# A change to a kernel

A Trainium2 kernel in raw Bass. Each change is traced through the code before it is run; then its result is given, and at the end why.

## The inputs

From the reference program:

~~~python
kernel_name = 'mk_xattn_seq_d2_seqx_r4_06a0a1'
~~~

The reference program's inputs, by name, type and shape:

~~~text
x: float32 [8, 100, 512]
ctx_2048: float32 [8, 361, 512]
mask_BxS2_bf1: bool [8, 361]
L0_xattn_ln1_scale: float32 [512]
L0_xattn_ln1_offset: float32 [512]
L0_xattn_wq1: float32 [512, 2048]
L0_xattn_bq1: float32 [2048]
L0_xattn_wk1: float32 [512, 2048]
L0_xattn_bk1: float32 [2048]
L0_xattn_wv1: float32 [512, 2048]
L0_xattn_bv1: float32 [2048]
L0_xattn_wo1: float32 [2048, 512]
L0_xattn_bo1: float32 [512]
L0_xattn_bias_k1: float32 [1, 1, 16, 128]
L0_xattn_bias_v1: float32 [1, 1, 16, 128]
L0_xattn_ln2_scale: float32 [512]
L0_xattn_ln2_offset: float32 [512]
L0_xattn_wq2: float32 [512, 2048]
L0_xattn_bq2: float32 [2048]
L0_xattn_wk2: float32 [512, 2048]
L0_xattn_bk2: float32 [2048]
L0_xattn_wv2: float32 [512, 2048]
L0_xattn_bv2: float32 [2048]
L0_xattn_wo2: float32 [2048, 512]
L0_xattn_bo2: float32 [512]
L0_xattn_bias_k2: float32 [1, 1, 16, 128]
L0_xattn_bias_v2: float32 [1, 1, 16, 128]
L0_xattn_ln_mlp_scale: float32 [512]
L0_xattn_ln_mlp_offset: float32 [512]
L0_xattn_w_fc1: float32 [512, 2048]
L0_xattn_b_fc1: float32 [2048]
L0_xattn_w_fc2: float32 [2048, 512]
L0_xattn_b_fc2: float32 [512]
L1_xattn_ln1_w: float32 [512]
L1_xattn_ln1_b: float32 [512]
L1_xattn_q_w: float32 [512, 512]
L1_xattn_q_b: float32 [512]
L1_xattn_k_w: float32 [512, 512]
L1_xattn_k_b: float32 [512]
L1_xattn_v_w: float32 [512, 512]
L1_xattn_v_b: float32 [512]
L1_xattn_cproj_w: float32 [512, 512]
L1_xattn_cproj_b: float32 [512]
L1_xattn_ln2_w: float32 [512]
L1_xattn_ln2_b: float32 [512]
L1_xattn_fc_w: float32 [512, 2048]
L1_xattn_fc_b: float32 [2048]
L1_xattn_proj_w: float32 [2048, 512]
L1_xattn_proj_b: float32 [512]
~~~

## The kernel

This version passes the check below. Parts that the changes do not touch are left out, as marked.

~~~python
import itertools
from contextlib import ExitStack
import concourse.bass as bass
from concourse import mybir
ALU = mybir.AluOpType
ACT = mybir.ActivationFunctionType
F32 = mybir.dt.float32
F32R = mybir.dt.float32r
U8 = mybir.dt.uint8
P = 128
BATCH, LQ, LK, D = 8, 100, 361, 512
NB = BATCH // 2
ROWS = NB * LQ
LT = LK + 1
DC = D // P
TC = 3
TK = [P, P, LT - 2 * P]
PW = TC * P
HEADS = 16
HG = 4
HD1 = 32
FF = 16
# ... lines 23 to 26 left out
GN = 16
NU = GN * 16
NTAIL = 11
LAG = 3
PB = 3
STAGE = 3
MS = 4
MB = 3
NF = 2 * FF
NS = 2 * 16
NU1 = NS * HG
NAT, TRA = TC * D, DC * LT
CTXW = 3072
HALF_T = TRA // 2
# ... lines 41 to 54 left out
def stage_of(G):
    return (G // HG) % 2, (G // HG) // 2
def tails(n):
    G, u = divmod(n, 16)
# ... lines 59 to 66 left out
        elif u in (5, 6):
# ... lines 68 to 86 left out
def mlp_norm_at(m, F, u):
    return MLP_NORM[m].get(F - u)
T_MLP = [270, 350]
T_ATT1 = 304
def job_list():
# ... lines 92 to 100 stand in the diff
                add(16 * G + 11 + h // 2, "q", G + 1, h)
                add(16 * G + 13 + h, "k", G + 1, h)
            if G + 1 < GN:
                add(16 * G + 14 + h, "v", G, h)
# ... lines 105 to 113 left out
    for f in range(1, NF):
        if f + 2 <= NF - 1:
            add(T_MLP[0] + f - 1, "a", f + 2)
# ... lines 117 to 127 stand in the diff
        add(T_MLP[1] + f - 1, "b", F + f)
    return [(due, key) for due, _, key in sorted(jobs)]
JOBS = job_list()
JOB = {key: j for j, (_, key) in enumerate(JOBS)}
IN_W1 = {("a", 1): 0, ("b", 0): 1, ("a", 2): 2, **{("1c", 1, j): j for j in range(4)}}
# ... lines 133 to 140 stand in the diff
    G, k = divmod(un, 16)
    return 16 * G + (7 + k if k < 12 else 19)
def natural_load_step(un):
# ... lines 144 to 151 left out
for i_ in range(2, 4 * GN):
# ... lines 153 to 158 stand in the diff
    col = column_table()
    norms = [("L0_xattn_ln1_scale", "L0_xattn_ln1_offset"), ("L0_xattn_ln2_scale", "L0_xattn_ln2_offset"),
             ("L0_xattn_ln_mlp_scale", "L0_xattn_ln_mlp_offset"), ("L1_xattn_ln1_w", "L1_xattn_ln1_b"),
             ("L1_xattn_ln2_w", "L1_xattn_ln2_b")]
# ... lines 163 to 169 stand in the diff
        def sb(name, shape, dt, at=None, skip=0):
# ... lines 171 to 183 left out
        qT = sb("qT", [P, 2, HG * ROWS], F32R)
        hT0 = sb("hT", [P, 2, DC * ROWS], F32R)
        xT = sb("xT", [P, 2, DC * ROWS], F32)
        kring = sb("kring", [P, HG, 2, D], F32R)
        mring = sb("mring", [P, MS, 2, D], F32R)
        stage = sb("stage", [P, STAGE, D], F32)
        ctxT = sb("ctxT", [P, 2, 2, TRA], F32R)
# ... lines 191 to 202 left out
        stat = sb("stat", [P, 16], F32)
        nmax, denom, rden, eps = stat[:, 0:4], stat[:, 4:8], stat[:, 8:12], stat[:, 12:13]
        ctxT_raw = sb("ctxT_raw", [P, 2, 2, TRA], F32, place["ctxT"])
        ctxN_raw = sb("ctxN_raw", [P, DC, 2, PW], F32, place["ctxN"])
        hT1 = sb("hT1", [P, 2, DC * ROWS], F32R, place["qT"])
        HT = [hT0, hT1]
# ... lines 209 to 219 left out
        q3 = sb("q3", [3 * HD1, 2, HG, 4 * LQ], F32R, place["U"])
        k3 = sb("k3", [3 * HD1, 2, HG, LT], F32R, place["U"], 12800)
        v1 = sb("v1", [P, 2, 2, TC * D], F32R, place["U"], 25600)
# ... lines 223 to 229 stand in the diff
        V_BANK = [5, 6, 7, 5]
        O_LAST = [5, 6, 7, 4]
        ACC = [2, 3, 4, 7]
# ... lines 233 to 237 left out
        def sem(name):
            return ctx.enter_context(nc.semaphore(name))
        S.cols_in = sem("cols_in")
        S.ident_cleared = sem("ident_cleared")
        S.ident_ready = sem("ident_ready")
        S.mean_ready = sem("mean_ready")
        S.prob_cleared = sem("prob_cleared")
        S.extra_a = sem("extra_a")
        S.extra_ready = sem("extra_ready")
        S.eps_ready = sem("eps_ready")
        S.w_hi = sem("w_hi")
        S.wb_hi = sem("wb_hi")
        S.w_ready = sem("w_ready")
        S.q_mm = sem("q_mm")
        S.k_mm = sem("k_mm")
        S.s_mm = sem("s_mm")
        S.t_mm = sem("t_mm")
        S.u_mm = sem("u_mm")
        S.v_mm = sem("v_mm")
        S.o_mm = sem("o_mm")
        S.q_hi = sem("q_hi")
        S.q_lo = sem("q_lo")
        S.k_hi = sem("k_hi")
        S.k_lo = sem("k_lo")
        S.k_col = sem("k_col")
        S.nm_ready = sem("nm_ready")
        S.exp_ready = sem("exp_ready")
        S.rden_ready = sem("rden_ready")
        S.p_ready = sem("p_ready")
        S.pt_hi = sem("pt_hi")
        S.pt_lo = sem("pt_lo")
        S.p0_copied = sem("p0_copied")
        S.u_hi = sem("u_hi")
        S.u_lo = sem("u_lo")
        S.v_tmp = sem("v_tmp")
        S.v_hi = sem("v_hi")
        S.v_lo = sem("v_lo")
        S.x_add = sem("x_add")
        S.ln_sum = sem("ln_sum")
        S.ln_mean = sem("ln_mean")
        S.ln_cent = sem("ln_cent")
        S.ln_sq = sem("ln_sq")
        S.ln_ss = sem("ln_ss")
        S.ln_var = sem("ln_var")
        S.ln_std = sem("ln_std")
        S.ln_rstd = sem("ln_rstd")
        S.ln_cs = sem("ln_cs")
        S.ln_y = sem("ln_y")
        S.ln_hi = sem("ln_hi")
        S.ln_lo = sem("ln_lo")
        S.up_mm = sem("up_mm")
        S.dn_mm = sem("dn_mm")
        S.m_mm = sem("m_mm")
        S.m_gelu = sem("m_gelu")
        S.m_hi = sem("m_hi")
        S.m_lo = sem("m_lo")
        S.m_add = sem("m_add")
        S.q1_mm = sem("q1_mm")
        S.q1_hi = sem("q1_hi")
        S.q1_lo = sem("q1_lo")
        S.p1_cleared = sem("p1_cleared")
        S.mask_a = sem("mask_a")
        S.mask_ready = sem("mask_ready")
        S.k1_mm = sem("k1_mm")
        S.k1_hi = sem("k1_hi")
        S.k1_lo = sem("k1_lo")
        S.v1_mm = sem("v1_mm")
        S.v1_hi = sem("v1_hi")
        S.v1_lo = sem("v1_lo")
        S.s1_mm = sem("s1_mm")
        S.nm1_ready = sem("nm1_ready")
        S.exp1_ready = sem("exp1_ready")
        S.rden1_ready = sem("rden1_ready")
        S.p1_ready = sem("p1_ready")
        S.p1_act = sem("p1_act")
        S.t1_mm = sem("t1_mm")
        S.pt1_hi = sem("pt1_hi")
        S.pt1_lo = sem("pt1_lo")
        S.a_mm = sem("a_mm")
# ... lines 317 to 323 stand in the diff
        S.k1w_hi = sem("k1w_hi")
        S.k1w_lo = sem("k1w_lo")
        S.v1w_in = sem("v1w_in")
        S.v1w_hi = sem("v1w_hi")
        S.v1w_lo = sem("v1w_lo")
        S.c_mm = sem("c_mm")
        S.c_add = sem("c_add")
        S.cT_hi = sem("cT_hi")
# ... lines 332 to 340 stand in the diff
        S.qs_out = [sem(f"qs_out{k}") for k in range(2)]
        S.qm_in = [sem(f"qm_in{k}") for k in range(2)]
        S.out_saved = [sem(f"out_saved{k}") for k in range(2)]
        def f32(ap):
            return ap.bitcast(F32)
        def two(t):
            return [t[:, p_] for p_ in range(2)]
        def place_of(key):
            if key in IN_W1:
                return two(w1[:, IN_W1[key]])
            if key[0] == "k":
                return two(kring[:, key[2]])
            return two(mring[:, M_AT[key] % MS])
        def w_cols(key, c):
            return [w[:, c * P:(c + 1) * P] for w in place_of(key)]
        def released(key):
            kind = key[0]
            if kind == "q":
                return S.q_mm, HG * key[1] + key[2] + 1
            if kind == "v":
                return S.v_mm, HG * key[1] + key[2] + 1
            if kind == "o":
                return S.o_mm, DC * key[1] + DC
            if kind == "a":
                return S.up_mm, key[1] + 1
            if kind == "b":
                return S.dn_mm, key[1] + 1
            if kind == "1q":
                return S.q1_mm, 4 + key[1] + 1
            return S.c_mm, DC
# ... lines 371 to 377 left out
        def hT_c(hT, p_, c):
            return hT[:, p_, c * ROWS:(c + 1) * ROWS]
# ... lines 380 to 393 left out
        def head_col(name, G, h):
            layer = stage_of(G)[1]
            k = col[f"L0_xattn_{name}{layer + 1}"] + HG * (G % HG) + h
            return cols[:, k:k + 1]
        def col_c(name, c):
# ... lines 399 to 410 stand in the diff
            if li < 6:
# ... lines 412 to 414 left out
            return S.c_add, DC * (li - 7)
# ... lines 416 to 422 stand in the diff
            if Q < 4:
                return Q % 2, 32 * (Q // 2)
# ... lines 425 to 430 stand in the diff
        S_CPROJ = NS // 2 + BEHIND + 1
# ... lines 432 to 454 left out
        def _(sp):
            loaded = [0]
            def load_jobs(upto):
                for j in range(loaded[0], min(upto, len(JOBS))):
                    if j >= STAGE:
# ... lines 460 to 474 stand in the diff
                if un >= DC:
                    sp.wait_ge(S.u_mm, un - DC + 1)
                sp.dma_start(ctxN_raw[:, c, 1, :], T["ctx"][stage_of(G)[0] * NB + b, :, c * PW:(c + 1) * PW])\
# ... lines 478 to 485 left out
            def save_q(Q):
                half, j = divmod(Q, 4)
# ... lines 488 to 506 left out
            def load_k(s):
# ... lines 508 to 510 left out
                else:
                    sp.wait_ge(S.o_mm, DC * GN)
# ... lines 513 to 535 stand in the diff
                sp.wait_ge(S.up_mm, 3)
                sp.wait_ge(S.dn_mm, 1)
                for j in range(4):
                    sp.dma_start(w1_raw[:, j, 1, :], T["1v"][j]).then_inc(S.v1w_in, 16)
            def load_keys_weight():
                sp.wait_ge(S.k_mm, NU)
                for j in range(4):
                    sp.dma_start(kring_raw[:, j, 1, :], T["1k"][j]).then_inc(S.k1w_in, 16)
            def load_mask(b):
                if b < 2:
                    sp.wait_ge(S.v_tmp, HG * GN)
                else:
                    sp.wait_ge(S.mask_ready, b - 1)
                sp.dma_start(mask_u8[0:LQ, b % 2, 0:LK], T["mask"][b:b + 1, :].broadcast_to([LQ, LK]))\
                    .then_inc(S.mask_in[b % 2], 16)
# ... lines 551 to 557 stand in the diff
            load_jobs(STAGE)
            load_jobs(STAGE + 2)
            load_ctxT(1)
            load_jobs(len([key for due, key in JOBS if due < 0]))
            for c in range(DC):
                load_ctxN(c)
# ... lines 564 to 569 stand in the diff
                    if un >= DC:
                        load_ctxN(un)
                if n % 4 == 3 and 0 <= n // 4 - 1 < 4 * GN:
# ... lines 573 to 593 left out
            load_q(1)
# ... lines 595 to 602 stand in the diff
                    load_ctxT(4 * GN + s // 4 + 2)
                if s % 4 == 2 and s // 4 + 2 < BATCH:
                    load_mask(s // 4 + 2)
                if s - 1 - S_Q1 in range(4):
# ... lines 607 to 616 stand in the diff
                    save_out(0, F - FF)
            load_jobs(len(JOBS))
# ... lines 619 to 623 left out
        def _(pool):
# ... lines 625 to 628 left out
            def place_free(key):
                kind = key[0]
# ... lines 631 to 637 left out
                elif M_AT[key] >= MS:
                    pool.wait_ge(*released(IN_M[M_AT[key] - MS]))
            def split(j):
                key = JOBS[j][1]
                src = stage[:, j % STAGE, :]
# ... lines 643 to 649 stand in the diff
                    pool.wait_ge(S.w_hi, POOL_HIGH[j])
                nc.gpsimd.tensor_tensor(lo, src, f32(hi), ALU.subtract).then_inc(S.w_ready, 1)
            def convert_mask(b):
                if b < 2:
                    pool.wait_ge(S.v_lo, HG * GN)
# ... lines 655 to 658 left out
                nc.gpsimd.tensor_scalar(mask, mask_u8[0:LQ, b % 2, 0:LK], 1.0, 1.0, ALU.mult, ALU.mult)\
# ... lines 660 to 675 stand in the diff
                if lnb_free(li):
                    pool.wait_ge(*lnb_free(li))
                dst = lnb[:, 0, :]
                nc.gpsimd.tensor_tensor(dst, x_c(half, 0), x_c(half, 1), ALU.add).then_inc(S.ln_sum, 1)
                for c in (2, 3):
                    pool.wait_ge(S.ln_sum, 3 * li + c - 4)
                    nc.gpsimd.tensor_tensor(dst, dst, x_c(half, c), ALU.add).then_inc(S.ln_sum, 1)
            def norm_square_sum(li):
# ... lines 684 to 687 left out
                for c in (2, 3):
                    pool.wait_ge(S.ln_sq, DC * li + c + 1)
                    pool.wait_ge(S.ln_ss, 3 * li + c - 4)
                    nc.gpsimd.tensor_tensor(dst, dst, ln_q[k][:, c, :], ALU.add).then_inc(S.ln_ss, 1)
            def norm_scale(li):
                k = norm_buffer(li)
                pool.wait_ge(S.ln_rstd, 2 * li + 2)
                for c in range(DC):
                    y = ln_c[k][:, c, :]
# ... lines 697 to 703 stand in the diff
            extra += [(s7 + 0.3, 0, norm_sum, 7), (s7 + 2.9, 0, norm_square_sum, 7), (s7 + 6.6, 0, norm_scale, 7),
                      (s8 + 0.95, 0, norm_sum, 8),
                      (s8 + 4.6, 0, norm_square_sum, 8), (s8 + 8.6, 0, norm_scale, 8)]
# ... lines 707 to 714 left out
        def _(pe):
            def split_mms(dst, parts_l, parts_r, first, last):
                order = [(0, 0), (0, 1), (1, 0)]
                for k, (a, b) in enumerate(order):
                    mm = pe.matmul(dst, parts_l[a], parts_r[b], start=first and k == 0,
                                   stop=last and k == len(order) - 1)
                return mm
            def tile_ready(key):
                pe.wait_ge(S.w_ready, JOB[key] + 1)
            def norm_ready(li):
# ... lines 725 to 732 stand in the diff
                for c in range(DC):
                    pe.wait_ge(S.ln_sq, c + 1)
                    mm = pe.matmul(bank[T_BANK][:, 0:ROWS], mean_w[:], ln_q[0][:, c, :], start=c == 0, stop=c == DC - 1)
                mm.then_inc(S.ln_var, 1)
            def norm_mean(li):
                pe.wait_ge(S.ln_sum, 3 * li)
                if li <= 4:
                    pe.wait_ge(S.q_lo, HG * HG * li)
# ... lines 741 to 748 left out
            def queries(G, h):
# ... lines 750 to 765 stand in the diff
                G, b, h = n // 16, n % 16 // HG, n % HG
                i = n // HG
                key = ("k", G, h)
                if b == 0:
                    tile_ready(key)
                if n >= 2:
                    pe.wait_ge(S.k_lo, n - 1)
                for c in range(DC):
                    if h == 0 and c % 2 == 0:
                        pe.wait_ge(S.cT_hi, 2 * i + c // 2 + 1)
                        pe.wait_ge(S.cT_lo, 2 * i + c // 2 + 1)
                    mm = split_mms(bank[n % 2][:, 0:LT], w_cols(key, c), ctxT_c(i, c), c == 0, c == DC - 1)
                mm.then_inc(S.k_mm, 1)
# ... lines 779 to 791 left out
            def turn(n):
# ... lines 793 to 795 left out
                for t in range(TC):
                    mm = pe.transpose(bank[T_BANK][:, t * LQ:(t + 1) * LQ], prob[0:LQ, n % PB, t * P:(t + 1) * P],
                                      ident[0:LQ, 0:LQ])
                mm.then_inc(S.t_mm, 1)
            def value_sums(G, k):
                un = 16 * G + k
# ... lines 802 to 805 left out
                pe.wait_ge(S.cN_hi, un + 1)
# ... lines 807 to 812 stand in the diff
                    K = TK[t]
                    mm = split_mms(bank[U_BANK[c % 2]][:, 0:ROWS],
                                   [ctxN[0:K, c, p_, t * P:(t + 1) * P] for p_ in range(2)],
                                   [pT[0:K, b % 2, p_, t * ROWS:(t + 1) * ROWS] for p_ in range(2)],
                                   t == 0, t == TC - 1)
                mm.then_inc(S.u_mm, 1)
            def values(G, h):
# ... lines 820 to 830 left out
                for c in range(DC):
                    mm = split_mms(bank[V_BANK[h]][:, 0:ROWS], w_cols(key, c), [u_head(p_, c, h) for p_ in range(2)],
                                   c == 0, c == DC - 1)
                mm.then_inc(S.v_mm, 1)
            def project(G, c):
                for h in range(HG):
# ... lines 837 to 849 left out
                    mm = split_mms(o_bank(G, c)[:, 0:ROWS], w_cols(key, c), [v_out(p_, h) for p_ in range(2)],
                                   h == 0, h == HG - 1)
                mm.then_inc(S.o_mm, 1)
            def up(f):
# ... lines 854 to 861 left out
                elif f == 2:
                    pe.wait_ge(S.x_add, DC * GN - 2)
                elif f == NF + 2:
                    pe.wait_ge(S.v1_lo, BATCH * TC)
                else:
                    pe.wait_ge(S.m_gelu, f - MB + 1)
# ... lines 868 to 874 stand in the diff
                mm.then_inc(S.up_mm, 1)
            def down(f):
# ... lines 877 to 880 left out
                if f == 0:
                    pe.wait_ge(S.nm_ready, NU)
# ... lines 883 to 888 left out
                for c in range(DC):
                    mm = split_mms(bank[ACC[c]][:, 0:ROWS], w_cols(key, c), gelu_parts(f),
# ... lines 891 to 894 left out
            def queries1(Q):
                half, j = divmod(Q, 4)
# ... lines 897 to 904 left out
                for c in range(DC):
                    mm = split_mms(q1_bank(Q), w_cols(key, c), [hT_c(hT0, 0, c), hT_c(hT0, 1, c)], c == 0, c == DC - 1)
                mm.then_inc(S.q1_mm, 1)
            def values1(b, t, chunks):
                i = 4 * GN + b
                if chunks[0] == 0:
# ... lines 911 to 914 left out
                    elif b == 0:
# ... lines 916 to 923 stand in the diff
                if c == DC - 1:
                    mm.then_inc(S.v1_mm, 1)
            def keys1(s, chunks):
                b, j = divmod(s, 4)
                i = 4 * GN + b
                if chunks[0] == 0:
                    if b == 0:
# ... lines 931 to 938 stand in the diff
                        pe.wait_ge(S.k1_lo, s)
                for c in chunks:
                    w = [kring[:, j, p_, c * P:(c + 1) * P] for p_ in range(2)]
                    mm = split_mms(bank[K1_BANK][:, 0:LT], w, ctxT_c(i, c), c == 0, c == DC - 1)
                if c == DC - 1:
                    mm.then_inc(S.k1_mm, 1)
# ... lines 945 to 968 left out
            def value_sums1(s, t):
# ... lines 970 to 978 left out
                mm = split_mms(bank[A1_BANK][:, 0:ROWS],
# ... lines 980 to 984 left out
            def project1(half, c):
                if c == 0:
                    for j in range(4):
                        tile_ready(("1c", half, j))
                    pe.wait_ge(S.at_in, (half + 1) * 16 * 64)
                    if half == 0:
                        pe.wait_ge(S.q1_lo, 8)
                    else:
                        pe.wait_ge(S.y_lo, NS)
                else:
# ... lines 995 to 1011 stand in the diff
                if LAG <= n < NU + LAG:
                    turn(n - LAG)
                if n == NU + 4:
# ... lines 1015 to 1084 left out
        def _(act):
            def high(dst, src, bias=0.0):
                return nc.scalar.activation(dst, src, ACT.Identity, bias=bias)
# ... lines 1088 to 1092 left out
            def norm_scale(li, chunks=range(DC)):
                k = norm_buffer(li)
                for c in chunks:
                    act.wait_ge(S.ln_sq, DC * li + c + 1)
                    nc.scalar.activation(ln_c[k][:, c, :], ln_c[k][:, c, :], ACT.Identity,
                                         scale=col_c(norm_cols(li)[0], c)).then_inc(S.ln_cs, 1)
# ... lines 1099 to 1102 left out
            def norm_high(li, chunks=range(DC)):
                k = norm_buffer(li)
                for c in chunks:
                    act.wait_ge(S.ln_y, DC * li + c + 1)
# ... lines 1107 to 1116 stand in the diff
                r, h = divmod(n, HG)
                act.wait_ge(S.t_mm, n + 1)
                high(p_rows(pT[:, r % 2, 0, :], h), turned(bank[T_BANK])).then_inc(S.pt_hi, 1)
                if h == 0 and r >= 2:
                    act.wait_ge(S.p0_in[(r - 2) % NB], 16 * ((r - 2) // NB + 1))
                high(p0_row[0:1, r % 2, h * LQ:(h + 1) * LQ], bank[T_BANK][0:1, 0:LQ]).then_inc(S.p0_copied, 1)
# ... lines 1123 to 1135 left out
            def gelu_high(f):
                bias, _, gelu = mlp[f // NF]
                act.wait_ge(S.up_mm, f + 1)
                if f == 0:
                    act.wait_ge(S.u_mm, NU)
                elif f == NF:
                    act.wait_ge(S.a_mm, NS - 4)
# ... lines 1143 to 1146 left out
                nc.scalar.activation(g, up_bank(f), gelu, bias=col_c(bias, f % FF))\
# ... lines 1148 to 1158 stand in the diff
                if Q == 0:
                    act.wait_ge(S.ln_lo, DC * 7)
# ... lines 1161 to 1185 left out
                nc.scalar.activation(x, x, ACT.Identity, scale=rden[0:LQ, k:k + 1]).then_inc(S.p1_act, 1)
# ... lines 1187 to 1193 stand in the diff
            def value_weight_high(j):
                act.wait_ge(S.v1w_in, 64)
                high(w1[:, j, 0, :], w1_raw[:, j, 1, :]).then_inc(S.v1w_hi, 1)
            def key_weight_high(j):
                act.wait_ge(S.k1w_in, 64)
                high(kring[:, j, 0, :], kring_raw[:, j, 1, :]).then_inc(S.k1w_hi, 1)
            def context_high(i, halves=(0, 1)):
                act.wait_ge(S.ctxT_in[i % 2], 16 * (i // 2 + 1))
                for k in halves:
                    a = slice(k * HALF_T, (k + 1) * HALF_T)
                    high(ctxT[:, i % 2, 0, a], ctxT_raw[:, i % 2, 1, a]).then_inc(S.cT_hi, 1)
            def natural_high(un):
                c = un % DC
# ... lines 1207 to 1220 stand in the diff
                if 1 <= n <= NU:
                    exponent(n - 1)
                if n == NU + 4:
# ... lines 1224 to 1247 left out
                if norm_at(n, VAR_STEP):
                    norm_scale(norm_at(n, VAR_STEP))
                if norm_at(n, 10):
# ... lines 1251 to 1256 stand in the diff
                        key1_high(0)
# ... lines 1258 to 1276 stand in the diff
                query1_high(Q)
# ... lines 1278 to 1323 left out
        def _(dve):
            def low(dst, src, bias, hi):
                return nc.vector.scalar_tensor_tensor(out=dst, in0=src, scalar=bias, in1=f32(hi),
                                                      op0=ALU.add, op1=ALU.subtract)
# ... lines 1328 to 1352 left out
            def norm_square_sum(li):
# ... lines 1354 to 1356 left out
                nc.vector.tensor_tensor(dst, ln_q[k][:, 0, :], ln_q[k][:, 1, :], ALU.add).then_inc(S.ln_ss, 1)
                for c in (2, 3):
                    dve.wait_ge(S.ln_sq, DC * li + c + 1)
                    dve.wait_ge(S.ln_ss, 3 * li + c - 4)
                    nc.vector.tensor_tensor(dst, dst, ln_q[k][:, c, :], ALU.add).then_inc(S.ln_ss, 1)
            def norm_rstd(li, parts=(0, 1)):
                dve.wait_ge(S.ln_std, li + 1)
# ... lines 1364 to 1373 stand in the diff
            def norm_low(li, chunks=range(DC)):
                k = norm_buffer(li)
                for c in chunks:
                    dve.wait_ge(S.ln_hi, DC * li + c + 1)
                    low(hT_c(HT[k], 1, c), ln_c[k][:, c, :], col_c(norm_cols(li)[1], c), hT_c(HT[k], 0, c))\
                        .then_inc(S.ln_lo, 1)
# ... lines 1380 to 1386 stand in the diff
                dve.wait_ge(S.k_hi, n + 1)
                nc.vector.tensor_scalar(kT[:, n % 2, :, 0], f32(extra_k[:, layer, HG * (G % HG) + h, :]), 1.0, None,
                                        ALU.mult).then_inc(S.k_col, 1)
                low(kT[:, n % 2, 1, 1:LT], bank[n % 2][:, 1:LT], head_col("bk", G, h), kT[:, n % 2, 0, 1:LT])\
                    .then_inc(S.k_lo, 1)
# ... lines 1392 to 1501 left out
            def context_low(i, k):
                a = slice(k * HALF_T, (k + 1) * HALF_T)
                dve.wait_ge(S.cT_hi, 2 * i + k + 1)
                rest(ctxT[:, i % 2, 1, a], ctxT_raw[:, i % 2, 1, a], ctxT[:, i % 2, 0, a]).then_inc(S.cT_lo, 1)
            def natural_low(un):
                c = un % DC
                dve.wait_ge(S.cN_hi, un + 1)
                rest(ctxN[:, c, 1, :], ctxN_raw[:, c, 1, :], ctxN[:, c, 0, :]).then_inc(S.cN_lo, 1)
# ... lines 1510 to 1523 stand in the diff
                nc.vector.tensor_copy(extra_k[:, layer, :, 0], cols[:, bk:bk + HEADS]).then_inc(S.extra_a, 1)
                dve.wait_ge(S.extra_a, 1 + layer)
                nc.vector.tensor_tensor(extra_k[:, layer, :, 1], cols[:, bk:bk + HEADS],
# ... lines 1527 to 1539 stand in the diff
                if 1 <= n <= NU:
                    normalise(n - 1)
                if n == NU + 4:
# ... lines 1543 to 1587 left out
            def mlp_steps(m):
                for F in range(NF):
# ... lines 1590 to 1605 left out
                    if mlp_norm_at(m, F, 3):
                        norm_centre(mlp_norm_at(m, F, 3))
                    if mlp_norm_at(m, F, 4):
# ... lines 1609 to 1621 stand in the diff
                query1_low(Q)
# ... lines 1623 to 1707 left out
~~~

## The check

Each version is built for the chip and then run in the instruction-level simulator with its race detector on. The run must end, and the outputs must be finite and agree with the reference within bounds. A version can fail by a data race, a semaphore race, a deadlock, NaN or inf, wrong values, a read of memory that it has not written, or a refusal by the build. The simulator fills memory that was never written with NaN and refuses most reads of bytes that still belong to an earlier tile. The race detector takes semaphore waits and drains, with what follows from them, as order. Queue order serves between TensorE's matmuls and transposes, except in the row-tile case below; on another engine it does not order a compute instruction's write after an earlier compute instruction's read, whatever the distance. It also counts as data races, when nothing orders them, two engines on one PSUM bank and 32-partition quadrant, reads included; two matmuls from different row tiles of one tiling mode into one bank and quadrant; and two Pool instructions in which different Q7 cores both read or both write the same 16 partitions, the cores being counted from each operand's start partition. A wait on an engine's compute instruction covers its earlier compute instructions. Most reads of SBUF or PSUM bytes last written under another tensor's name are refused, padding included.

## Change 1, to the kernel above

~~~diff
--- before.py
+++ after.py
@@ -92,9 +92,8 @@
     jobs = []
     def add(due, *key):
         jobs.append((due, len(jobs), key))
-    for h in range(HG):
-        add(-1, "k", 0, h)
-        add(-1, "q", 0, h)
+    for kind, h in (("k", 0), ("k", 1), ("q", 0), ("k", 2), ("k", 3), ("q", 1), ("q", 2), ("q", 3)):
+        add(-1, kind, 0, h)
     for G in range(GN):
         for h in range(HG):
             if G + 1 < GN:
@@ -117,11 +116,11 @@
         add(T_MLP[0] + f - 1, "b", f)
     for j in range(4):
         add(T_MLP[0] + NF - 2 + j // 2, "1q", j)
-        add(T_ATT1 + 14, "1c", 0, j)
-        add(T_ATT1 + 30, "1c", 1, j)
+        add(T_ATT1 + 12 + j, "1c", 0, j)
+        add(T_ATT1 + 29 + j // 2, "1c", 1, j)
     F = NF
-    for t in (("a", F), ("a", F + 1), ("b", F), ("a", F + 2)):
-        add(T_ATT1 + 20, *t)
+    for k, t in enumerate((("a", F), ("a", F + 1), ("b", F), ("a", F + 2))):
+        add(T_ATT1 + 20 + k, *t)
     for f in range(1, NF):
         if f + 2 < NF:
             add(T_MLP[1] + f - 1, "a", F + f + 2)
@@ -133,8 +132,9 @@
 IN_M = [key for _, key in JOBS if key not in IN_W1 and key[0] != "k"]
 M_AT = {key: i for i, key in enumerate(IN_M)}
 def by_scalar(key):
-    return key[0] == "b" and key[1] % NF > 0
+    return key[0] == "b" and key[1] % NF > 0 or key[0] == "a" and key[1] % NF > 2
 POOL_HIGH = list(itertools.accumulate(not by_scalar(key) for _, key in JOBS))
+SCALAR_HIGH = list(itertools.accumulate(by_scalar(key) for _, key in JOBS))
 def jobs_due(step):
     return sum(due <= step for due, _ in JOBS)
 def sum_step(un):
@@ -153,6 +153,7 @@
     for k_ in range(2):
         CONTEXT_HIGH.setdefault(4 * (i_ - 1) + [1 + k_, 1, 1, 1][(i_ - 1) % 4], []).append((i_, k_))
         CONTEXT_LOW.setdefault(4 * (i_ - 1) + [3, 3, 1 + k_, 1 + k_][(i_ - 1) % 4], []).append((i_, k_))
+SAVED = [4, 5, 6, 7, 20, 21, 22, 23]
 BY_POOL = [1, 2, 3, 4, 7, 8]
 MASK_DUE = [296, 297] + [T_ATT1 + 4 * (b - 1) + 1 for b in range(2, BATCH)]
 def build(nc, T, out):
@@ -163,7 +164,7 @@
     mlp = [("L0_xattn_b_fc1", "L0_xattn_b_fc2", ACT.Gelu),
            ("L1_xattn_fc_b", "L1_xattn_proj_b", ACT.Gelu_apprx_tanh)]
     k_dram = nc.dram_tensor("k_parts", [NS, P, 2, LT], F32, kind="Internal").ap()
-    y_dram = nc.dram_tensor("y_parts", [NS, P, 2, ROWS], F32, kind="Internal").ap()
+    c_dram = nc.dram_tensor("c_parts", [BATCH, P, 2, TRA], F32, kind="Internal").ap()
     q_dram = nc.dram_tensor("q_parts", [BATCH, P, 2, 4, LQ], F32, kind="Internal").ap()
     with ExitStack() as ctx:
         place = {"next": 16512}
@@ -223,7 +224,7 @@
         prob1 = sb("prob1", [P, PB, PW], F32, place["prob"])
         mask_off = sb("mask_off", [P, 2, LT], F32, place["prob"], 4608)
         qs = [sb("qs0", [P, 2, ROWS], F32R, place["lnb"]), sb("qs1", [P, 2, ROWS], F32R, place["prob"], 7520)]
-        attnT, heads_out = qT, qs[1]
+        attnT, heads_out = [qT, hT0], qs[1]
         bank = [ctx.enter_context(nc.psum_tensor(f"bank{i}", [P, 512], F32)) for i in range(8)]
         M_BANK, T_BANK = 5, 4
         U_BANK = [6, 7]
@@ -317,7 +318,6 @@
         S.y_hi = sem("y_hi")
         S.y_lo = sem("y_lo")
         S.at_in = sem("at_in")
-        S.y_out = sem("y_out")
         S.k1_out = [sem(f"k1_out{k}") for k in range(2)]
         S.k3_in = [sem(f"k3_in{k}") for k in range(2)]
         S.k1w_in = sem("k1w_in")
@@ -332,9 +332,12 @@
         S.cT_lo = sem("cT_lo")
         S.cN_hi = sem("cN_hi")
         S.cN_lo = sem("cN_lo")
+        S.x0_in = [sem(f"x0_in{k}") for k in range(2)]
+        S.table_a = sem("table_a")
         S.x_in = [sem(f"x_in{k}") for k in range(2)]
         S.w_in = [sem(f"w_in{k}") for k in range(STAGE)]
         S.ctxT_in = [sem(f"ctxT_in{k}") for k in range(2)]
+        S.ctx_saved = sem("ctx_saved")
         S.ctxN_in = [sem(f"ctxN_in{k}") for k in range(DC)]
         S.p0_in = [sem(f"p0_in{b}") for b in range(NB)]
         S.mask_in = [sem(f"mask_in{k}") for k in range(2)]
@@ -399,12 +402,14 @@
             return cols[:, col[name] + c:col[name] + c + 1]
         def ctxT_c(i, c, t0=0, t1=LT):
             return [ctxT[:, i % 2, p_, c * LT + t0:c * LT + t1] for p_ in range(2)]
+        def parts_in(i):
+            return S.ctxT_in[i % 2], 16 * 2 * GN + 32 * ((i - 4 * GN) // 2 + 1)
         def norm_half(li):
             return li % 2
         def norm_cols(li):
             return norms[li // 2]
         def norm_buffer(li):
-            return 1 if li in (5, 9) else 0
+            return 1 if li in (5, 8) else 0
         def x_complete(li):
             if li < 2:
                 return S.x_in[li], 16
@@ -416,7 +421,7 @@
         def hT_free(li):
             if li <= 4:
                 return S.q_mm, 16 * li
-            return {5: (S.s_mm, NU), 6: (S.up_mm, FF), 7: (S.q1_mm, 4), 8: (S.q1_mm, 8), 9: (S.c_mm, 2 * DC)}[li]
+            return {5: (S.s_mm, NU), 6: (S.up_mm, FF), 7: (S.q1_mm, 4), 8: (S.c_mm, DC), 9: (S.c_mm, 2 * DC)}[li]
         def lnb_free(li):
             return {7: (S.qs_out[0], 64), 8: (S.qs_out[0], 192)}.get(li)
         def qs_of(Q):
@@ -425,6 +430,8 @@
             return 0, 64 + 32 * (Q - 4)
         def o_bank(G, c):
             return bank[O_LAST[c] if G == GN - 1 else M_BANK]
+        def q_bank(G, h):
+            return bank[(V_BANK[h] if G == 0 else M_BANK)][:, 0:ROWS]
         KEYS1 = [[0, 1], [2, 3], [], []]
         VALUES1 = [[], [], [0, 1], [2, 3]]
         AHEAD, BEHIND = 3, 2
@@ -460,15 +467,27 @@
                         sp.wait_ge(S.w_ready, j - STAGE + 1)
                     sp.dma_start(stage[:, j % STAGE, :], source_of(JOBS[j][1])).then_inc(S.w_in[j % STAGE], 16)
                     loaded[0] = j + 1
+            def save_ctxT(i, p_):
+                sp.wait_ge(S.cT_lo, 2 * i + 2)
+                batch = stage_of(i // NB)[0] * NB + i % NB
+                sp.dma_start(c_dram[batch, :, p_], ctxT_raw[:, i % 2, p_, :]).then_inc(S.ctx_saved, 16)
             def load_ctxT(i):
                 if i >= 2:
                     before = i - 2
                     if before < 4 * GN:
                         sp.wait_ge(S.k_mm, HG * before + HG)
+                        if before in SAVED:
+                            sp.wait_ge(S.ctx_saved, 32 * (SAVED.index(before) + 1))
                     else:
                         sp.wait_ge(S.k1_mm, 4 * (before - 4 * GN) + 4)
                         sp.wait_ge(S.v1_mm, TC * (before - 4 * GN) + TC)
-                batch = stage_of(i // NB)[0] * NB + i % NB if i < 4 * GN else i - 4 * GN
+                if i >= 4 * GN:
+                    sp.wait_ge(S.ctx_saved, 32 * BATCH)
+                    for p_ in range(2):
+                        sp.dma_start(ctxT_raw[:, i % 2, p_, :], c_dram[i - 4 * GN, :, p_])\
+                            .then_inc(S.ctxT_in[i % 2], 16)
+                    return
+                batch = stage_of(i // NB)[0] * NB + i % NB
                 sp.dma_start(ctxT_raw[:, i % 2, 1, :], T["ctx"][batch, :, NAT:NAT + TRA]).then_inc(S.ctxT_in[i % 2], 16)
             def load_ctxN(un):
                 G, b, c = un // 16, un % 16 // DC, un % DC
@@ -513,23 +532,14 @@
                 for k, _, k_part in PARTS3:
                     sp.dma_start(f32(k3[k * HD1:(k + 1) * HD1, s % 2]),
                                  k_dram[s, :, k_part].rearrange("(i r) n -> r i n", i=HG)).then_inc(S.k3_in[s % 2], 16)
-            def save_heads(t):
-                sp.wait_ge(S.y_lo, t + 1)
-                sp.dma_start(y_dram[t], f32(heads_out[:])).then_inc(S.y_out, 16)
-            def load_heads(t):
-                b, j = divmod(t, 4)
-                sp.wait_ge(S.y_out, 16 * (t + 1))
-                if b >= NB:
-                    sp.wait_ge(S.c_mm, DC)
-                for i in range(HG):
-                    r, a = slice(i * HD1, (i + 1) * HD1), j * ROWS + b % NB * LQ
-                    sp.dma_start(f32(attnT[r, :, a:a + LQ]), y_dram[t, r, :, i * LQ:(i + 1) * LQ]).then_inc(S.at_in, 16)
             def move_heads(t):
                 b, j = divmod(t, 4)
                 sp.wait_ge(S.y_lo, t + 1)
+                if b >= NB:
+                    sp.wait_ge(S.q1_mm, 8)
                 for i in range(HG):
                     r, a = slice(i * HD1, (i + 1) * HD1), j * ROWS + b % NB * LQ
-                    sp.dma_start(f32(attnT[r, :, a:a + LQ]), f32(heads_out[r, :, i * LQ:(i + 1) * LQ]))\
+                    sp.dma_start(f32(attnT[b // NB][r, :, a:a + LQ]), f32(heads_out[r, :, i * LQ:(i + 1) * LQ]))\
                         .then_inc(S.at_in, 16)
             def load_values_weight():
                 sp.wait_ge(S.v_tmp, HG * GN)
@@ -551,7 +561,9 @@
             def save_out(half, c):
                 sp.wait_ge(S.m_add, DC * (2 + half) + c + 1)
                 sp.dma_start(out[half, :, c * ROWS:(c + 1) * ROWS], x_c(half, c)).then_inc(S.out_saved[half], 16)
-            sp.dma_start(xT[:, 0], T["x"][0]).then_inc(S.x_in[0], 16)
+            for k in range(2):
+                a = slice(2 * k * ROWS, (2 * k + 2) * ROWS)
+                sp.dma_start(xT[:, 0, a], T["x"][0, :, a]).then_inc(S.x0_in[k], 16)
             load_jobs(1)
             load_ctxT(0)
             sp.dma_start(cols[:], T["cols"]).then_inc(S.cols_in, 16)
@@ -564,6 +576,8 @@
             sp.dma_start(xT[:, 1], T["x"][1]).then_inc(S.x_in[1], 16)
             for n in range(NU + NTAIL):
                 load_jobs(jobs_due(n - 1) + STAGE)
+                if n % 4 in (1, 2) and n // 4 in SAVED:
+                    save_ctxT(n // 4, n % 4 - 1)
                 if n % 4 == 0 and n // 4 + 1 in range(2, 4 * GN):
                     load_ctxT(n // 4 + 1)
                 for un in NATURAL.get(n, ()):
@@ -595,8 +609,6 @@
             for s in range(NS + BEHIND):
                 if s + 1 < NS:
                     load_k(s + 1)
-                if s >= BEHIND + 1:
-                    save_heads(s - BEHIND - 1)
                 if s + AHEAD - 1 < NS:
                     save_k(s + AHEAD - 1)
                 if s % 4 == 1 and s // 4 + 2 < BATCH:
@@ -607,10 +619,9 @@
                     save_q(4 + s - 1 - S_Q1)
                 if s % 4 == 3 and s // 4 + 1 in range(2, BATCH):
                     load_q(s // 4 + 1)
-                if s >= BEHIND + 1:
-                    load_heads(s - BEHIND - 1)
                 load_jobs(jobs_due(T_ATT1 + s - 1) + STAGE)
-            move_heads(NS - 1)
+                if s >= BEHIND:
+                    move_heads(s - BEHIND)
             for F in range(NF):
                 load_jobs(jobs_due(T_MLP[1] + F - 1) + STAGE)
                 if F - FF in range(DC):
@@ -643,7 +654,7 @@
                 hi, lo = place_of(key)
                 pool.wait_ge(S.w_in[j % STAGE], 16 * (j // STAGE + 1))
                 if by_scalar(key):
-                    pool.wait_ge(S.wb_hi, key[1] - key[1] // NF)
+                    pool.wait_ge(S.wb_hi, SCALAR_HIGH[j])
                 else:
                     place_free(key)
                     nc.gpsimd.tensor_scalar(hi, src, 1.0, 1.0, ALU.mult, ALU.mult).then_inc(S.w_hi, 1)
@@ -660,16 +671,6 @@
                     .then_inc(S.mask_a, 1)
                 pool.wait_ge(S.mask_a, b + 1)
                 nc.gpsimd.tensor_scalar(mask, mask, -1.0, FMAX, ALU.add, ALU.mult).then_inc(S.mask_ready, 1)
-            def split_context(i):
-                pool.wait_ge(S.ctxT_in[i % 2], 16 * (i // 2 + 1))
-                for k in range(2):
-                    a = slice(k * HALF_T, (k + 1) * HALF_T)
-                    src, hi = ctxT_raw[:, i % 2, 1, a], ctxT[:, i % 2, 0, a]
-                    nc.gpsimd.tensor_scalar(hi, src, 1.0, 1.0, ALU.mult, ALU.mult).then_inc(S.cT_hi, 1)
-                    pool.wait_ge(S.cT_hi, 2 * i + k + 1)
-                    nc.gpsimd.tensor_tensor(ctxT[:, i % 2, 1, a], src, f32(hi), ALU.subtract).then_inc(S.cT_lo, 1)
-            def second_context(b):
-                split_context(4 * GN + b)
             def norm_sum(li):
                 half = norm_half(li)
                 pool.wait_ge(*x_complete(li))
@@ -697,7 +698,6 @@
                     pool.wait_ge(S.ln_cs, DC * BY_POOL.index(li) + c + 1)
                     nc.gpsimd.tensor_tensor(y, y, lnb[:, 1, :], ALU.mult).then_inc(S.ln_y, 1)
             extra = [(due, 3, convert_mask, b) for b, due in enumerate(MASK_DUE)]
-            extra += [(T_ATT1 + 4 * (b - 2) + 2.2, 2, second_context, b) for b in range(2, BATCH)]
             for n0, li in LN_GROUP.items():
                 extra += [(n0 - 6.5, 0, norm_sum, li), (n0 + 3.6, 0, norm_square_sum, li), (n0 + 9.4, 0, norm_scale, li)]
             s7, s8 = T_ATT1, T_ATT1 + S_CPROJ
@@ -725,8 +725,8 @@
                 pe.wait_ge(S.ln_hi, DC * li + DC)
                 pe.wait_ge(S.ln_lo, DC * li + DC)
             def first_mean():
-                pe.wait_ge(S.x_in[0], 16)
                 for c in range(DC):
+                    pe.wait_ge(S.x0_in[c // 2], 16)
                     mm = pe.matmul(bank[M_BANK][:, 0:ROWS], mean_w[:], x_c(0, c), start=c == 0, stop=c == DC - 1)
                 mm.then_inc(S.ln_mean, 1)
             def first_var():
@@ -750,16 +750,21 @@
                 key = ("q", G, h)
                 tile_ready(key)
                 if h == 0:
-                    if G % HG == 0:
+                    if G % HG == 0 and G:
                         norm_ready(G // HG)
                     if G >= 2:
                         pe.wait_ge(S.x_add, DC * (G - 2) + DC)
                     elif G == 1:
                         pe.wait_ge(S.q_lo, HG)
-                else:
+                elif G:
                     pe.wait_ge(S.q_lo, HG * G + h)
+                elif h == 3:
+                    pe.wait_ge(S.q_lo, 1)
                 for c in range(DC):
-                    mm = split_mms(bank[M_BANK][:, 0:ROWS], w_cols(key, c), [hT_c(hT0, 0, c), hT_c(hT0, 1, c)],
+                    if G == 0 and h == 0:
+                        pe.wait_ge(S.ln_hi, c + 1)
+                        pe.wait_ge(S.ln_lo, c + 1)
+                    mm = split_mms(q_bank(G, h), w_cols(key, c), [hT_c(hT0, 0, c), hT_c(hT0, 1, c)],
                                    c == 0, c == DC - 1)
                 mm.then_inc(S.q_mm, 1)
             def keys(n):
@@ -807,6 +812,8 @@
                 pe.wait_ge(S.cN_lo, un + 1)
                 if un >= 2:
                     pe.wait_ge(S.u_lo, un - 1)
+                else:
+                    pe.wait_ge(S.q_lo, un + 2)
                 if G >= 1 and k < 2:
                     pe.wait_ge(S.v_tmp, HG * (G - 1) + 2 + k)
                 for t in range(TC):
@@ -868,7 +875,7 @@
                 li = {0: 4, FF: 5, 2 * FF: 8, 3 * FF: 9}
                 if f in li:
                     norm_ready(li[f])
-                hT = HT[f // FF % 2]
+                hT = HT[norm_buffer([4, 5, 8, 9][f // FF])]
                 for c in range(DC):
                     mm = split_mms(up_bank(f), w_cols(key, c), [hT_c(hT, 0, c), hT_c(hT, 1, c)],
                                    c == 0, c == DC - 1)
@@ -916,8 +923,7 @@
                         pe.wait_ge(S.q1_lo, {1: 4, 2: 3}[t])
                     else:
                         pe.wait_ge(S.v1_lo, TC * b + t)
-                    pe.wait_ge(S.cT_hi, 2 * i + 2)
-                    pe.wait_ge(S.cT_lo, 2 * i + 2)
+                    pe.wait_ge(*parts_in(i))
                 for c in chunks:
                     mm = split_mms(v1_bank(b, t)[0:TK[t], :], ctxT_c(i, c, t * P, t * P + TK[t]),
                                    two(w1[:, c]), c == 0, c == DC - 1)
@@ -931,8 +937,7 @@
                         pe.wait_ge(S.k1w_hi, j + 1)
                         pe.wait_ge(S.k1w_lo, j + 1)
                     if j == 0:
-                        pe.wait_ge(S.cT_hi, 2 * i + 2)
-                        pe.wait_ge(S.cT_lo, 2 * i + 2)
+                        pe.wait_ge(*parts_in(i))
                     if s == 0:
                         pe.wait_ge(S.m_gelu, NF - 1)
                     else:
@@ -995,17 +1000,17 @@
                     pe.wait_ge(S.c_add, DC * half + c)
                 for j in range(4):
                     mm = split_mms(bank[CPROJ_BANK[half]][:, 0:ROWS], w_cols(("1c", half, j), c),
-                                   [attnT[:, p_, j * ROWS:(j + 1) * ROWS] for p_ in range(2)], j == 0, j == 3)
+                                   [attnT[half][:, p_, j * ROWS:(j + 1) * ROWS] for p_ in range(2)], j == 0, j == 3)
                 mm.then_inc(S.c_mm, 1)
             pe.wait_ge(S.mean_ready, 1)
             first_mean()
             first_var()
-            keys(0)
-            keys(1)
+            for n in range(4):
+                keys(n)
             queries(0, 0)
             pe.wait_ge(S.ident_ready, 1)
             for n in range(NU + NTAIL):
-                if 2 <= n < NU:
+                if 4 <= n < NU:
                     keys(n)
                 if 1 <= n <= NU:
                     logits(n - 1)
@@ -1107,10 +1112,12 @@
                     high(hT_c(HT[k], 0, c), ln_c[k][:, c, :], col_c(norm_cols(li)[1], c)).then_inc(S.ln_hi, 1)
             def query_high(G, h):
                 act.wait_ge(S.q_mm, HG * G + h + 1)
-                high(qT[:, 0, h * ROWS:(h + 1) * ROWS], bank[M_BANK][:, 0:ROWS], head_col("bq", G, h))\
+                high(qT[:, 0, h * ROWS:(h + 1) * ROWS], q_bank(G, h), head_col("bq", G, h))\
                     .then_inc(S.q_hi, 1)
             def key_high(n):
                 act.wait_ge(S.k_mm, n + 1)
+                if n in (2, 3):
+                    act.wait_ge(S.s_mm, n - 1)
                 high(kT[:, n % 2, 0, 1:LT], bank[n % 2][:, 1:LT], head_col("bk", n // 16, n % HG))\
                     .then_inc(S.k_hi, 1)
             def turned_high(n):
@@ -1148,11 +1155,11 @@
                     .then_inc(S.m_gelu, 1)
                 act.wait_ge(S.m_gelu, f + 1)
                 high(gelu_parts(f)[0], g).then_inc(S.m_hi, 1)
-            def second_high(f):
-                j = JOB[("b", f)]
+            def tile_high(key):
+                j = JOB[key]
                 act.wait_ge(S.w_in[j % STAGE], 16 * (j // STAGE + 1))
-                act.wait_ge(*released(IN_M[M_AT[("b", f)] - MS]))
-                high(place_of(("b", f))[0], stage[:, j % STAGE, :]).then_inc(S.wb_hi, 1)
+                act.wait_ge(*released(IN_M[M_AT[key] - MS]))
+                high(place_of(key)[0], stage[:, j % STAGE, :]).then_inc(S.wb_hi, 1)
             def query1_high(Q):
                 half, j = divmod(Q, 4)
                 act.wait_ge(S.q1_mm, Q + 1)
@@ -1187,7 +1194,7 @@
             def value_sum1_high(s):
                 act.wait_ge(S.a_mm, s + 1)
                 if s:
-                    act.wait_ge(S.y_out, 16 * s)
+                    act.wait_ge(S.at_in, 64 * s)
                 else:
                     act.wait_ge(S.qs_out[1], 64)
                 high(heads_out[:, 0, :], bank[A1_BANK][:, 0:ROWS], col_c("L1_xattn_v_b", s % 4)).then_inc(S.y_hi, 1)
@@ -1207,14 +1214,19 @@
                 act.wait_ge(S.ctxN_in[c], 16 * (un // DC + 1))
                 high(ctxN[:, c, 0, :], ctxN_raw[:, c, 1, :]).then_inc(S.cN_hi, 1)
             act.wait_ge(S.eps_ready, 1)
+            nc.scalar.activation(stat[:, 13:14], eps, ACT.Square).then_inc(S.table_a, 1)
+            context_high(0)
             norm_square(0)
-            context_high(0)
+            nc.scalar.activation(stat[:, 14:15], eps, ACT.Sqrt).then_inc(S.table_a, 1)
             norm_std(0)
             act.wait_ge(S.cols_in, 16)
-            norm_high(0)
+            key_high(0)
+            norm_high(0, (0,))
+            key_high(1)
+            norm_high(0, (1, 2, 3))
             query_high(0, 0)
             for n in range(NU + NTAIL):
-                if n < NU:
+                if 2 <= n < NU:
                     key_high(n)
                 if LAG <= n < NU + LAG:
                     turned_high(n - LAG)
@@ -1251,6 +1263,8 @@
                     norm_high(norm_at(n, 10))
             def mlp_steps(m):
                 for F in range(NF):
+                    if F + 3 < NF:
+                        tile_high(("a", NF * m + F + 3))
                     if F + 2 < NF:
                         gelu_high(NF * m + F + 2)
                     elif m == 0 and F == NF - 2:
@@ -1258,19 +1272,19 @@
                     elif m == 0:
                         query1_high(0)
                     if F + 1 < NF:
-                        second_high(NF * m + F + 1)
+                        tile_high(("b", NF * m + F + 1))
                     if m == 0 and F in range(13, 17):
                         value_weight_high(F - 13)
                     if m == 0 and F in range(25, 29):
                         key_weight_high(F - 25)
-                    if m == 0 and F in (10, 11):
-                        context_high(4 * GN + F - 10)
                     if mlp_norm_at(m, F, 3):
                         norm_square(mlp_norm_at(m, F, 3))
                     if mlp_norm_at(m, F, 6):
                         norm_std(mlp_norm_at(m, F, 6))
                     if mlp_norm_at(m, F, 7):
-                        norm_high(mlp_norm_at(m, F, 7))
+                        norm_high(mlp_norm_at(m, F, 7), (0, 1) if m == 0 else range(DC))
+                    if m == 0 and mlp_norm_at(m, F, 8):
+                        norm_high(mlp_norm_at(m, F, 8), (2, 3))
             mlp_steps(0)
             key1_high(1)
             for Q in (1, 2, 3):
@@ -1364,10 +1378,10 @@
                 for k in parts:
                     a = slice(k * ROWS // 2, (k + 1) * ROWS // 2)
                     nc.vector.reciprocal(lnb[:, 1, a], lnb[:, 0, a]).then_inc(S.ln_rstd, 1)
-            def norm_scale(li):
+            def norm_scale(li, chunks=range(DC)):
                 k = norm_buffer(li)
                 dve.wait_ge(S.ln_rstd, 2 * li + 2)
-                for c in range(DC):
+                for c in chunks:
                     y = ln_c[k][:, c, :]
                     nc.vector.scalar_tensor_tensor(out=y, in0=y, scalar=col_c(norm_cols(li)[0], c),
                                                    in1=lnb[:, 1, :], op0=ALU.mult, op1=ALU.mult).then_inc(S.ln_y, 1)
@@ -1380,7 +1394,7 @@
             def query_low(G, h):
                 dve.wait_ge(S.q_hi, HG * G + h + 1)
                 a = slice(h * ROWS, (h + 1) * ROWS)
-                low(qT[:, 1, a], bank[M_BANK][:, 0:ROWS], head_col("bq", G, h), qT[:, 0, a]).then_inc(S.q_lo, 1)
+                low(qT[:, 1, a], q_bank(G, h), head_col("bq", G, h), qT[:, 0, a]).then_inc(S.q_lo, 1)
             def key_low(n):
                 G, h = n // 16, n % HG
                 layer = stage_of(G)[1]
@@ -1510,14 +1524,10 @@
             nc.vector.memset(mean_w[:], 1.0 / D).then_inc(S.mean_ready, 1)
             nc.vector.memset(eps, EPS).then_inc(S.eps_ready, 1)
             nc.vector.memset(prob[:], 0.0).then_inc(S.prob_cleared, 1)
-            dve.wait_ge(S.x_in[0], 16)
             norm_centre(0)
             context_low(0, 0)
             context_low(0, 1)
-            norm_rstd(0)
             dve.wait_ge(S.cols_in, 16)
-            norm_scale(0)
-            norm_low(0)
             for layer in range(2):
                 bk = col[f"L0_xattn_bias_k{layer + 1}"]
                 bias_v, bv = col[f"L0_xattn_bias_v{layer + 1}"], col[f"L0_xattn_bv{layer + 1}"]
@@ -1527,13 +1537,22 @@
                                         f32(extra_k[:, layer, :, 0]), ALU.subtract).then_inc(S.extra_ready, 1)
                 nc.vector.tensor_tensor(extra_v[:, layer, :], cols[:, bias_v:bias_v + HEADS],
                                         cols[:, bv:bv + HEADS], ALU.subtract).then_inc(S.extra_ready, 1)
+            norm_rstd(0)
             dve.wait_ge(S.extra_ready, 4)
             dve.wait_ge(S.prob_cleared, 1)
+            key_low(0)
+            norm_scale(0, (0, 1))
+            norm_low(0, (0,))
+            key_low(1)
+            norm_scale(0, (2,))
+            norm_low(0, (1,))
+            norm_scale(0, (3,))
+            norm_low(0, (2, 3))
             query_low(0, 0)
             for n in range(NU + NTAIL):
                 if 1 <= n <= NU:
                     maximum(n - 1)
-                if n < NU:
+                if 2 <= n < NU:
                     key_low(n)
                 if LAG <= n < NU + LAG:
                     turned_low(n - LAG)
@@ -1609,13 +1628,20 @@
                         norm_square_sum(mlp_norm_at(m, F, 4))
                     if mlp_norm_at(m, F, 6):
                         norm_rstd(mlp_norm_at(m, F, 6))
-                    if mlp_norm_at(m, F, 7):
-                        norm_scale(mlp_norm_at(m, F, 7))
-                    if mlp_norm_at(m, F, 8):
-                        norm_low(mlp_norm_at(m, F, 8))
-                    if m == 0 and F in (12, 13):
-                        context_low(4 * GN + F - 12, 0)
-                        context_low(4 * GN + F - 12, 1)
+                    if m == 0:
+                        if mlp_norm_at(m, F, 7):
+                            norm_scale(mlp_norm_at(m, F, 7), (0, 1))
+                        if mlp_norm_at(m, F, 8):
+                            norm_scale(mlp_norm_at(m, F, 8), (2, 3))
+                        if mlp_norm_at(m, F, 9):
+                            norm_low(mlp_norm_at(m, F, 9), (0, 1))
+                        if mlp_norm_at(m, F, 10):
+                            norm_low(mlp_norm_at(m, F, 10), (2, 3))
+                    else:
+                        if mlp_norm_at(m, F, 7):
+                            norm_scale(mlp_norm_at(m, F, 7))
+                        if mlp_norm_at(m, F, 8):
+                            norm_low(mlp_norm_at(m, F, 8))
             mlp_steps(0)
             key1_low(1)
             for Q in (1, 2, 3):
~~~

### Trace

1. The hunks, in order.
- `job_list`: first tiles become k0, k1, q0, k2, k3, q1, q2, q3; dues of "1c" and second-MLP tiles are spread.
- `by_scalar` takes "a" tiles above 2; `SCALAR_HIGH` counts `wb_hi`; `SAVED` is new.
- `c_dram` replaces `y_dram`; `attnT` becomes `[qT, hT0]`; `y_out` goes; `x0_in`, `table_a`, `ctx_saved` come.
- `parts_in`, `norm_buffer` (5, 8), `hT_free[8]`, `q_bank` (banks 5, 6, 7, 5 for G = 0).
- SP: `save_ctxT`, reload in `load_ctxT`, `move_heads` for every head, x half 0 in two DMAs.
- Pool: `split_context` removed.
- PE: `keys(0..3)` before `queries(0, 0)`; new waits in `queries`, `value_sums`, `values1`, `keys1`.
- ACT and DVE: new prologue order, `s_mm` wait in `key_high`, `tile_high`, norms split by chunk.

2. Prologue cycle? `keys(2)` waits `k_lo` ≥ 1 and `keys(3)` waits `k_lo` ≥ 2. Both `key_low(0)` and `key_low(1)` now stand in the DVE prologue. `key_low(1)` needs `k_hi` 2; ACT runs `key_high(0)`, `norm_high(0, (0,))` (needs `ln_y` 1, from `norm_scale(0, (0, 1))`, before `key_low(1)`), then `key_high(1)`. `norm_low(0, (2, 3))` needs `ln_hi` 3 and 4, which need `ln_y` 3 and 4, issued just before on DVE. `queries(0, 0)` waits `ln_hi`, `ln_lo` chunk by chunk, all produced without PE. Tiles k2, k3 are jobs 3, 4, split after q0 in job order. No cycle among these.

3. `kT` slot reuse. `key_high(2)` overwrites `kT[:, 0]` and waits `s_mm` ≥ 1, so `logits(0)` has read it; `key_high(3)` waits `s_mm` ≥ 2. ACT reaches them at n = 2, 3, PE issues `logits(0)` at n = 1. `key_low(2)` follows through `k_hi` 3. For n = 4, `keys(4)` is issued after `logits(2)` on PE, so `k_mm` 5 covers the reader. Bank 0 is rewritten by `keys(2)` only after `k_lo` 1. The head of `logits` (779 to 791) is left out.

4. `q_bank(0, h)`. Bank 5 held the mean; `ln_lo` ≥ 1 follows its reader through the centre, square, rstd chain. h = 3 reuses bank 5 behind `q_lo` ≥ 1. Banks 6, 7 (h = 1, 2) are `U_BANK`: `value_sums` un = 0 writes bank 6 behind `q_lo` 2, un = 1 bank 7 behind `q_lo` 3. `q_lo` follows `q_hi`, so ACT and DVE never meet on a bank. Closed.

5. x load. `x0_in[0]` and `x0_in[1]` each take one DMA; `first_mean` waits on both over c = 0..3. DVE drops its `x_in[0]` wait; `norm_centre` (left out) needs the mean, and `ln_mean` follows both waits. `x_complete(0)` returns `x_in[0]`, now never raised; is it called? Pool's `norm_sum` runs for `BY_POOL` = 1, 2, 3, 4, 7, 8, and li = 1 uses `x_in[1]`. The DVE callers are left out. `stat[:, 13:15]` is unused elsewhere, and `eps` is read behind `eps_ready`.

6. `SAVED` covers each batch? i = 4..7: G = 1, `stage_of(1)` = (0, 0), batches 0..3. i = 20..23: G = 5, `stage_of(5)` = (1, 0), batches 4..7. All eight slices, both parts, are written before the reload, which waits 32 × 8 = 256.

7. `ctxT_in` counts. Each slot takes 32 loads of 16 for i < 64: 512 = 16 × 2 × 16. Loads 64, 65 add 32 each: `parts_in` gives 544; i = 71 gives 512 + 128 = 640. The wait is for the full pair, and load i + 2 waits `k1_mm`, `v1_mm` of i, which follow that wait. The dropped `cT_hi`/`cT_lo` waits go with their producers. Exact.

8. `ctx_saved` is one semaphore for both slots; can another save fill a count? SP order: n = 17, 18 save 4 (reads slot 0); n = 20 `load_ctxT(6)` waits 32, with only those two issued. n = 21, 22 save 5; n = 24 waits 64; n = 28 waits 96; n = 32 waits 128. For i = 20: n = 84 waits 160; last, n = 96 waits 256. Each wait equals 16 × DMAs issued, the full count that the Trainium skill, DMA: Bandwidth & Descriptors, requires. Save 4's second DMA and save 5's first are separated by the wait at n = 20.

9. Names on the save. `save_ctxT` reads `ctxT_raw[:, i % 2, p_, :]` for p_ = 0, 1 after `cT_lo` ≥ 2i + 2. Who last wrote those bytes, under which name? Part 0: `high(ctxT[:, i % 2, 0, a], ...)` in `context_high`. Part 1: `rest(ctxT[:, i % 2, 1, a], ...)` in `context_low`, overwriting what the load wrote under `ctxT_raw`. `ctxT_raw` is a separate tensor, `sb("ctxT_raw", ..., place["ctxT"])`. Part 0 has never been written under `ctxT_raw` at n = 17. The check refuses most reads of bytes last written under another tensor's name. Every printed read of a raw alias in the passing code (`context_high`, `context_low`, `split_context`, `natural_high`, `natural_low`, `w1_raw`, `kring_raw`) reads bytes that a DMA wrote under that raw name, and its `save_heads` uses `f32(heads_out[:])`, a bitcast of the writer's own tensor. The first `save_ctxT(4, 0)` therefore reads `ctxT`'s bytes as `ctxT_raw`, on every schedule.

10. The mirror case. The reload writes `ctxT_raw[:, i % 2, p_, :]`, and `keys1`, `values1` read `ctxT_c(i, ...)` under `ctxT` with no split between. The same refusal, met later, at i = 64. The body of `sb` (171 to 183) is left out.

11. `wb_hi`. ACT order per F: a(F + 3), then b(F + 1). Job order: a(f + 2), b(f) due at f − 1, so a3, b1, a4, b2, … up to a31, b29, b30, b31; 60 per MLP. ACT gives a3, b1, a4, b2, and at F = 28 a31, b29, then b30, b31. `SCALAR_HIGH[j]` matches. `place_free` is replaced by the `released` wait in `tile_high`; a3 is not in `IN_W1`, so `M_AT` has it. `tile_high(a3)` now precedes `gelu_high(2)`; its release comes from the tile four ring places earlier, `("o", 15, 0)`, whose matmuls need no GELU.

12. Heads. `move_heads(t)` adds 4 × 16 to `at_in`; `value_sum1_high(s)` waits 64s, all issued, since move s needs `y_lo` s + 1. `project1` waits 1024 for half 0; moves from t = 16 on can already be raising it, but each was issued after ACT observed 1024. The loop s = 0..33 moves t = 0..31. Half 1 lands in `hT0` behind `q1_mm` ≥ 8, its last reader; written and read as `hT0`.

13. Norm buffers. li = 8 writes `hT1`, on `qT`'s bytes, behind `c_mm` ≥ 4, when `project1(0)` has read `attnT[0]`. li = 9 writes `hT0` behind `c_mm` ≥ 8. `up` maps f // 16 = 0..3 to buffers 0, 1, 1, 0, matching. `ln_c[1]` and `ln_q[1]` for li = 8 are placed in lines left out; their overlap cannot be formed.

14. Weighing. The prologue, bank, and semaphore counts close on printed lines. The fault of step 9 is certain on every schedule and falls at step n = 17, ahead of step 10 and of the open placement in step 13. The forecast is a refused read in `save_ctxT(4, 0)` of bytes belonging to `ctxT`.

Verdict before the run: it reads memory that it has not written, or goes out of bounds (chance of passing: 17 in 100).

### Result

The version read memory that it had not written, or went out of bounds.

~~~text
RuntimeError: Attempt to read data for sbuf tensor ctxT_raw_71 (id: 28) accessed memory that's potentially conflicting with
  - ctxT_57 (line 182, 
~~~

## Trying a fix

Step 9 found this: the message's reader `ctxT_raw_71` is `save_ctxT`'s source, and `ctxT_57` is the tensor under which the splits wrote; the message is cut after line 182. Both must use `f32(ctxT[...])`: the save, and also step 10's reload, whose bytes matmuls read as `ctxT`.

~~~diff
--- before.py
+++ after.py
@@ -471,5 +471,5 @@
                 sp.wait_ge(S.cT_lo, 2 * i + 2)
                 batch = stage_of(i // NB)[0] * NB + i % NB
-                sp.dma_start(c_dram[batch, :, p_], ctxT_raw[:, i % 2, p_, :]).then_inc(S.ctx_saved, 16)
+                sp.dma_start(c_dram[batch, :, p_], f32(ctxT[:, i % 2, p_, :])).then_inc(S.ctx_saved, 16)
             def load_ctxT(i):
                 if i >= 2:
@@ -485,5 +485,5 @@
                     sp.wait_ge(S.ctx_saved, 32 * BATCH)
                     for p_ in range(2):
-                        sp.dma_start(ctxT_raw[:, i % 2, p_, :], c_dram[i - 4 * GN, :, p_])\
+                        sp.dma_start(f32(ctxT[:, i % 2, p_, :]), c_dram[i - 4 * GN, :, p_])\
                             .then_inc(S.ctxT_in[i % 2], 16)
                     return
~~~

The save now reads the splits' bytes under their writer's name, and the reload leaves its bytes under the name that `keys1` and `values1` read. Addresses, byte counts, waits and increments stay as they were, so steps 6 to 8 still hold. The remaining risk is a fault hidden behind n = 17, above all the placement of `ln_c[1]` and `ln_q[1]` for norm 8, which left-out lines decide. A pass is more likely than not. Chance of passing: 77 in 100.

The patched version passed the check.

The run confirms that the rename clears the refusal and that norm 8's buffer placement, left open in the forecast, trips nothing in the check; the patched version was not run on a chip. The patch only quiets the check: addresses, waits and counts are unchanged, and nothing of the change is given up. Neither hunk was tested alone, so the reload's is not proven necessary.

## Why change 1 failed

The deciding rule is the check's own: most reads of SBUF or PSUM bytes last written under another tensor's name are refused, this DMA's source read among them. Before the change, the printed reads of `ctxT_raw` in `context_high` and `context_low` were protected because the load DMA had written part 1 under that name.

By the printed `sb` calls, both views name the same addresses as F32 behind the same waits (the body of `sb` is left out), so the repair changes names alone and only the checker objects here.

The trace in hindsight. Step 9 decided it. One clause of step 2 is false: the first norm's `ln_hi` and `ln_lo` are not produced without PE. The norm needs `first_mean` and `first_var`, and ACT's `key_high(0)` and `key_high(1)`, which wait on `k_mm` 1 and 2, stand ahead of `norm_high` chunks. All of these matmuls precede `queries(0, 0)` on PE, so the step's conclusion of no cycle holds. Step 10's second fault, the reload under `ctxT_raw`, is absent from the patched version, whose second hunk renames it; its failure alone was not run. The simulator pass with only these two lines altered settles, for the check, the doubts left open on left-out lines: the head of `logits` (step 3), the callers of `x_complete(0)` and `norm_centre` (step 5), the placement of `ln_c[1]` and `ln_q[1]` (step 13). Step 11 rested partly on left-out parts of `job_list`.

To carry over. When a change adds a read or a write of a buffer that has two tensors on the same bytes, check that each read uses the name of the last writer. A bitcast of the writer's tensor gives the other dtype without changing the name.
